# A change to a kernel

A Trainium2 kernel in raw Bass. Each change is traced through the code before it is run; then its result is given, and at the end why.

## The inputs

From the reference program:

~~~python
kernel_name = 'mk_cond_resid_d1_seqx_r2_26c2ff'
_drawn_inputs = setup_inputs
def setup_inputs(seed: int=0):
    np.random.seed(seed)
    _w = jnp.asarray
    def _rec_inputs():
        import jax
        import jax.numpy as jnp
        _rk = jax.random.key(seed)
        x = -0.000125 + 0.9999 * jax.random.normal(jax.random.fold_in(_rk, 1), (32, 512, 512), jnp.float32)
        _lenS = 512 - jax.random.randint(jax.random.fold_in(_rk, 7), (32,), 0, max(1, 512 // 4) + 1, jnp.int32)
        _lenS2 = 512 - jax.random.randint(jax.random.fold_in(_rk, 8), (32,), 0, max(1, 512 // 4) + 1, jnp.int32)
        cond_1024 = -0.00493535 + 1.00056 * jax.random.normal(jax.random.fold_in(_rk, 11), (32, 512), jnp.float32)
        return (x, cond_1024)
    x, cond_1024 = _rec_inputs()
    def _L0_cond_setup():
        import jax, jax.numpy as jnp
        import numpy as np
        import math
        N, T, D, H = (64, 256, 512, 512)
        def lstm_forward(x, h0, Wx, Wh, b):
            Hd = h0.shape[1]
            xW = jnp.einsum('ntd,dg->ntg', x, Wx) + b
            c0 = jnp.zeros_like(h0)
            def step(carry, xw_t):
                prev_h, prev_c = carry
                a = xw_t + prev_h @ Wh
                i = jax.nn.sigmoid(a[:, :Hd])
                f = jax.nn.sigmoid(a[:, Hd:2 * Hd])
                o = jax.nn.sigmoid(a[:, 2 * Hd:3 * Hd])
                g = jnp.tanh(a[:, 3 * Hd:])
                next_c = f * prev_c + i * g
                next_h = o * jnp.tanh(next_c)
                return ((next_h, next_c), next_h)
            (_, _), hs = jax.lax.scan(step, (h0, c0), jnp.swapaxes(xW, 0, 1))
            return jnp.swapaxes(hs, 0, 1)
        key = jax.random.key(seed)
        k1, k2, k3, k4 = jax.random.split(key, 4)
        x = jax.random.normal(k1, (N, T, D), dtype=jnp.float32)
        h0 = jax.random.normal(k2, (N, H), dtype=jnp.float32)
        Wx = jax.random.normal(k3, (D, 4 * H), dtype=jnp.float32) / math.sqrt(D)
        Wh = jax.random.normal(k4, (H, 4 * H), dtype=jnp.float32) / math.sqrt(H)
        b = jnp.zeros((4 * H,), dtype=jnp.float32)
        return {'x': x, 'h0': h0, 'Wx': Wx, 'Wh': Wh, 'b': b}
    _L0_cond_all = _L0_cond_setup()
    _L0_cond_in = {k: v for k, v in _L0_cond_all.items() if k in ('Wx', 'Wh', 'b')}
    del _L0_cond_all
    return {'x': x, 'cond_1024': cond_1024, 'L0_cond_Wx': _L0_cond_in['Wx'], 'L0_cond_Wh': _L0_cond_in['Wh'], 'L0_cond_b': _L0_cond_in['b']}
def setup_inputs(seed=0):
    import zlib
    import numpy as np
    out = dict(_drawn_inputs(seed))
    spreads = {'L0_cond_b': (0.0, 0.1)}
    factors = {}
    for name, (base, spread) in spreads.items():
        noise = np.random.default_rng([zlib.crc32(name.encode()), seed]).standard_normal(out[name].shape)
        drawn = base * np.exp(spread * noise) if base else spread * noise
        out[name] = jnp.asarray(drawn.astype(out[name].dtype))
    for name, factor in factors.items():
        out[name] = (out[name] * factor).astype(out[name].dtype)
    return out
~~~

## The kernel

This version passes the check below.

~~~python
from contextlib import ExitStack
import numpy as np
import concourse.bass as bass
from concourse import mybir
F32 = mybir.dt.float32
F32R = mybir.dt.float32r
F16 = mybir.dt.float16
I32 = mybir.dt.int32
ALU = mybir.AluOpType
ACT = mybir.ActivationFunctionType
AX = mybir.AxisListType
def lstm_residual(nc, x, h0, Wx, Wh, bias, out):
    B, T, D = x.shape
    H = h0.shape[1]
    G = 4 * H
    P = 128
    NJ = H // P
    C = P
    NCH = D // P
    L = 32
    ZW = 4 * C
    TB = P // B
    NB = T // TB
    BODY = 2
    MANT = 23
    EXP_ONE = 127
    TOP = 14
    H_TOP = 12
    LOW_FIELD = EXP_ONE - 30
    ctx = ExitStack()
    with ctx:
        def sb(name, shape, dt=F32):
            return ctx.enter_context(nc.sbuf_tensor(name, shape, dt))
        def bank(name):
            return ctx.enter_context(nc.psum_tensor(name, [P, 512], F32))
        def sem(name):
            return ctx.enter_context(nc.semaphore(name))
        wx_hi = sb("wx_hi", [P, NCH, G], F16)
        wx_lo = sb("wx_lo", [P, NCH, G], F16)
        wh_hi = sb("wh_hi", [P, NCH, G], F16)
        wh_lo = sb("wh_lo", [P, NCH, G], F16)
        wx_raw = sb("wx_raw", [P, NCH, G])
        wh_raw = sb("wh_raw", [P, NCH, G])
        bias_bc = sb("bias_bc", [P, ZW])
        x_in = sb("x_in", [P, 2, TB, C])
        x_T = sb("x_T", [P, NCH, TB, B])
        x_hi = sb("x_hi", [P, 2, NCH, TB * B], F16)
        x_lo = sb("x_lo", [P, 2, NCH, TB * B], F16)
        x_scaled = sb("x_scaled", [P, NCH * TB * B])
        x_res = sb("x_res", [P, 2, TB, C])
        y = sb("y", [P, 2, TB, C])
        h0_in = sb("h0_in", [P, C])
        h0_T = sb("h0_T", [P, NCH, B])
        zx = sb("zx", [P, ZW])
        act = sb("act", [P, ZW])
        fc = sb("fc", [P, C])
        ig = sb("ig", [P, C])
        c = sb("c", [P, C])
        tanh_c = sb("tanh_c", [P, C])
        h32 = sb("h32", [P, 2, C])
        h_hi = sb("h_hi", [P, C], F16)
        h_lo = sb("h_lo", [P, C], F16)
        hT_hi = sb("hT_hi", [P, NCH, B], F16)
        hT_lo = sb("hT_lo", [P, NCH, B], F16)
        wmax4 = sb("wmax4", [P, 2, NCH])
        wmax = sb("wmax", [P, 2])
        wmax_all = sb("wmax_all", [P, 2])
        wfield = sb("wfield", [P, 2], I32)
        wfield_c = sb("wfield_c", [P, 2], I32)
        w_scale = sb("w_scale", [P, 2], I32)
        zs_of_x = sb("zs_of_x", [P, 1])
        zs_of_h = sb("zs_of_h", [P, 1])
        scale_mul = sb("scale_mul", [P, 3], I32)
        scale_add = sb("scale_add", [P, 3], I32)
        xmax = sb("xmax", [P, 1])
        xmax_all = sb("xmax_all", [P, 1])
        xfield = sb("xfield", [P, 1], I32)
        xfield_n = sb("xfield_n", [P, 1], I32)
        zs = sb("zs", [P, 1], I32)
        scales = sb("scales", [P, 2, 3], I32)
        Z = [bank(f"Z{s}") for s in range(TB)]
        wx_loaded = [sem(f"wx_loaded{ch}") for ch in range(NCH)]
        wh_loaded = [sem(f"wh_loaded{ch}") for ch in range(NCH)]
        bias_loaded = sem("bias_loaded")
        h0_loaded = sem("h0_loaded")
        x_loaded = [sem("x_loaded0"), sem("x_loaded1")]
        res_loaded = [sem("res_loaded0"), sem("res_loaded1")]
        y_stored = [sem("y_stored0"), sem("y_stored1")]
        wx_hi_cut = sem("wx_hi_cut")
        wx_lo_cut = sem("wx_lo_cut")
        wh_hi_cut = sem("wh_hi_cut")
        wh_lo_cut = sem("wh_lo_cut")
        wmax4_done = sem("wmax4_done")
        wmax_done = sem("wmax_done")
        wmax_shared = sem("wmax_shared")
        wfield_done = sem("wfield_done")
        wfield_c_done = sem("wfield_c_done")
        w_scale_done = sem("w_scale_done")
        tables_done = sem("tables_done")
        h0_turned = sem("h0_turned")
        c_cleared = sem("c_cleared")
        xmax_done = sem("xmax_done")
        xmax_shared = sem("xmax_shared")
        xfield_done = sem("xfield_done")
        xfield_n_done = sem("xfield_n_done")
        zs_done = sem("zs_done")
        scales_done = sem("scales_done")
        x_turned = sem("x_turned")
        x_scaled_done = sem("x_scaled_done")
        xmax_seen = sem("xmax_seen")
        scales_seen = sem("scales_seen")
        x_hi_cut = sem("x_hi_cut")
        x_lo_cut = sem("x_lo_cut")
        xpart_done = sem("xpart_done")
        z_done = sem("z_done")
        zx_done = sem("zx_done")
        sig_done = sem("sig_done")
        tanh_g_done = sem("tanh_g_done")
        ig_done = sem("ig_done")
        c_done = sem("c_done")
        tanh_c_done = sem("tanh_c_done")
        h_hi_done = sem("h_hi_done")
        hT_hi_done = sem("hT_hi_done")
        h32_done = sem("h32_done")
        h_lo_done = sem("h_lo_done")
        hT_lo_done = sem("hT_lo_done")
        y_done = sem("y_done")
        x_view = x.rearrange("b t (j c) -> j b t c", j=NJ)
        out_view = out.rearrange("b t (j c) -> j b t c", j=NJ)
        wx_view = Wx.rearrange("(j ch l) g -> ch j l g", j=NJ, ch=NCH)
        wh_view = Wh.rearrange("(j ch l) g -> ch j l g", j=NJ, ch=NCH)
        bias_view = bias.rearrange("(g j c) -> j g c", g=4, j=NJ)
        h0_view = h0.rearrange("b (j c) -> j b c", j=NJ)
        HC = C // 2
        def half(tile, a):
            return tile[:, a * HC:(a + 1) * HC]
        def half_gates(tile, a):
            return tile.rearrange("p (g a c) -> p a g c", g=4, a=2)[:, a]
        def by_tile(w):
            return w.rearrange("p (g j c) -> p j g c", g=4, j=NJ)
        def as_tiles(w):
            return w.rearrange("p (j g c) -> p j g c", g=4, j=NJ)
        def x_scale(r):
            return scales[:, r, 0:1].bitcast(F32)
        def h_scale(r):
            return scales[:, r, 1:2].bitcast(F32)
        def z_unscale(r):
            return scales[:, r, 2:3].bitcast(F32)
        def started(value):
            return not isinstance(value, int) or value > 0
        def run_blocks(engine, block):
            def body(i, static):
                for r in range(BODY):
                    n = i * BODY + r
                    block(i, n, r, (lambda k, n=n: n + k < NB) if static else (lambda k: True))
            last = NB // BODY
            body(0, True)
            with engine.Fori(1, last - 2) as i:
                body(i, False)
            body(last - 2, True)
            body(last - 1, True)
        block_ctx = ctx.enter_context(nc.Block())
        @block_ctx.sync
        def _(sp):
            def load_x(n, r):
                for j in range(NJ):
                    sp.dma_start(x_in[L * j:L * j + B, r], x_view[j, :, bass.ds(n * TB, TB), :]).then_inc(x_loaded[r], 16)
            def load_res(n, r):
                for j in range(NJ):
                    sp.dma_start(x_res[L * j:L * j + B, r], x_view[j, :, bass.ds(n * TB, TB), :]).then_inc(res_loaded[r], 16)
            load_x(0, 0)
            load_x(1, 1)
            for ch in range(NCH):
                for j in range(NJ):
                    sp.dma_start(wx_raw[L * j:L * j + L, ch], wx_view[ch, j]).then_inc(wx_loaded[ch], 16)
            for j in range(NJ):
                sp.dma_start(h0_in[L * j:L * j + B], h0_view[j]).then_inc(h0_loaded, 16)
            for ch in range(NCH):
                for j in range(NJ):
                    sp.dma_start(wh_raw[L * j:L * j + L, ch], wh_view[ch, j]).then_inc(wh_loaded[ch], 16)
            for j in range(NJ):
                sp.dma_start(bias_bc[L * j:L * j + B].rearrange("p (g c) -> p g c", g=4),
                             bias_view[j].partition_broadcast(B)).then_inc(bias_loaded, 16)
            load_res(0, 0)
            sp.wait_ge(x_turned, 1)
            load_x(2, 0)
            def block(i, n, r, has):
                if has(3):
                    sp.wait_ge(x_turned, n + 2)
                    load_x(n + 3, 1 - r)
                if has(1):
                    if started(n):
                        sp.wait_ge(y_done, n * TB)
                    load_res(n + 1, 1 - r)
                sp.wait_ge(y_done, n * TB + TB)
                for j in range(NJ):
                    sp.dma_start(out_view[j, :, bass.ds(n * TB, TB), :], y[L * j:L * j + B, r]).then_inc(y_stored[r], 16)
            run_blocks(sp, block)
            for r in range(2):
                sp.wait_ge(y_stored[r], 16 * NJ * (NB // 2))
        @block_ctx.tensor
        def _(pe):
            pe.wait_ge(x_turned, 1)
            for ch in range(NCH):
                pe.wait_ge(wx_loaded[ch], 16 * NJ)
                raw = by_tile(wx_raw[:, ch])
                for j in range(NJ):
                    nc.tensor.matmul(Z[0][L * j:L * j + B, :], x_T[:, ch, 0, :], raw[:, j],
                                     start=(ch == 0), stop=False)
            pe.wait_ge(h0_turned, 1)
            for ch in range(NCH):
                pe.wait_ge(wh_loaded[ch], 16 * NJ)
                raw = by_tile(wh_raw[:, ch])
                for j in range(NJ):
                    mm = nc.tensor.matmul(Z[0][L * j:L * j + B, :], h0_T[:, ch, :], raw[:, j],
                                          start=False, stop=(ch == NCH - 1))
            mm.then_inc(z_done, 1)
            def input_part(t, s, r):
                if isinstance(t, int) and t == 1:
                    pe.wait_ge(wx_hi_cut, NCH)
                    pe.wait_ge(wx_lo_cut, NCH)
                if started(t - TB):
                    pe.wait_ge(zx_done, 2 * (t - TB) + 2)
                for ch in range(NCH):
                    for k, (xp, wp) in enumerate(((x_hi, wx_hi), (x_hi, wx_lo), (x_lo, wx_hi))):
                        for j in range(NJ):
                            mm = nc.tensor.matmul(Z[s][L * j:L * j + B, :], xp[:, r, ch, s * B:(s + 1) * B],
                                                  wp[:, ch, j * ZW:(j + 1) * ZW],
                                                  start=(ch == 0 and k == 0), stop=False)
                mm.then_inc(xpart_done, 1)
            def recurrent_part(t, s):
                for part, ht in enumerate((hT_hi, hT_lo)):
                    for ch in range(NCH):
                        if part == 0 and ch % 2 == 0:
                            pe.wait_ge(hT_hi_done, 2 * t - 1 + ch // 2)
                        if part == 1 and ch == 0:
                            pe.wait_ge(hT_lo_done, t)
                        for w in ((wh_hi, wh_lo) if part == 0 else (wh_hi,)):
                            for j in range(NJ):
                                mm = nc.tensor.matmul(Z[s][L * j:L * j + B, :], ht[:, ch, :], w[:, ch, j * ZW:(j + 1) * ZW],
                                                      start=False, stop=(part == 1 and ch == NCH - 1))
                mm.then_inc(z_done, 1)
            def block(i, n, r, has):
                for s in range(TB):
                    t = n * TB + s
                    if isinstance(t, int) and t == 0:
                        pe.wait_ge(x_hi_cut, 1)
                        pe.wait_ge(x_lo_cut, 1)
                    if isinstance(t, int) and t == 1:
                        pe.wait_ge(wh_hi_cut, NCH)
                        pe.wait_ge(wh_lo_cut, NCH)
                    if started(t):
                        recurrent_part(t, s)
                    if s < TB - 1:
                        input_part(t + 1, s + 1, r)
                    elif has(1):
                        pe.wait_ge(x_hi_cut, n + 2)
                        pe.wait_ge(x_lo_cut, n + 2)
                        input_part(t + 1, 0, 1 - r)
            run_blocks(pe, block)
        @block_ctx.scalar
        def _(sc):
            def cut_x_hi(n, r, busy):
                sc.wait_ge(x_turned, n + 1)
                sc.wait_ge(scales_done, n + 1)
                if busy is not None:
                    sc.wait_ge(xpart_done, busy)
                nc.scalar.activation(x_hi[:, r], x_T[:, :, :, :].rearrange("p ch t b -> p ch (t b)"), ACT.Copy,
                                     scale=x_scale(r)).then_inc(x_hi_cut, 1)
            sc.wait_ge(w_scale_done, 1)
            for ch in range(NCH):
                nc.scalar.activation(as_tiles(wx_hi[:, ch]), by_tile(wx_raw[:, ch]), ACT.Copy,
                                     scale=w_scale[:, 0:1].bitcast(F32)).then_inc(wx_hi_cut, 1)
            sc.wait_ge(w_scale_done, 2)
            for ch in range(NCH):
                nc.scalar.activation(as_tiles(wh_hi[:, ch]), by_tile(wh_raw[:, ch]), ACT.Copy,
                                     scale=w_scale[:, 1:2].bitcast(F32)).then_inc(wh_hi_cut, 1)
                if ch == 0:
                    cut_x_hi(0, 0, None)
            def block(i, n, r, has):
                for s in range(TB):
                    t = n * TB + s
                    for a in range(2):
                        sc.wait_ge(zx_done, 2 * t + 1 + a)
                        nc.scalar.activation(half_gates(act, a)[:, 0:3], half_gates(zx, a)[:, 0:3],
                                             ACT.Sigmoid).then_inc(sig_done, 1)
                        nc.scalar.activation(half_gates(act, a)[:, 3], half_gates(zx, a)[:, 3],
                                             ACT.Tanh).then_inc(tanh_g_done, 1)
                    for a in range(2):
                        sc.wait_ge(c_done, 2 * t + 1 + a)
                        nc.scalar.activation(half(tanh_c, a), half(c, a), ACT.Tanh).then_inc(tanh_c_done, 1)
                    if has(1) and s == 1:
                        cut_x_hi(n + 1, 1 - r, n * TB - 1 if started(n) else None)
            run_blocks(sc, block)
        @block_ctx.vector
        def _(v):
            def turn_x(n, r, count):
                v.wait_ge(x_loaded[r], 16 * NJ * count)
                if started(n):
                    v.wait_ge(x_hi_cut, n)
                    v.wait_ge(x_lo_cut, n)
                nc.vector.transpose(x_T[:, :, :, :].rearrange("p ch t b -> p t ch b"),
                                    x_in[:, r].rearrange("p t (ch l) -> p t ch l", ch=NCH)).then_inc(x_turned, 1)
            def max_of_x(n, r, count):
                v.wait_ge(x_loaded[r], 16 * NJ * count)
                if started(n):
                    v.wait_ge(scales_done, n)
                nc.vector.tensor_reduce(xmax[:, :], x_in[:, r].rearrange("p t c -> p (t c)"), AX.X, ALU.max,
                                        apply_absolute_value=True).then_inc(xmax_done, 1)
            def scale_block(n, r):
                v.wait_ge(xmax_shared, n + 1)
                nc.vector.tensor_scalar(xfield[:, :], xmax_all[:, :].bitcast(I32), 255 << MANT, None,
                                        ALU.bitwise_and).then_inc(xfield_done, 1)
                v.wait_ge(xfield_done, n + 1)
                nc.vector.tensor_scalar(xfield_n[:, :], xfield[:, :], float(LOW_FIELD << MANT), -1.0,
                                        ALU.max, ALU.mult).then_inc(xfield_n_done, 1)
                v.wait_ge(xfield_n_done, n + 1)
                nc.vector.tensor_scalar(zs[:, :], xfield_n[:, :], zs_of_x[:, :], zs_of_h[:, :],
                                        ALU.add, ALU.min).then_inc(zs_done, 1)
                v.wait_ge(zs_done, n + 1)
                nc.vector.scalar_tensor_tensor(scales[:, r], scale_mul[:, :], zs[:, :], scale_add[:, :],
                                               ALU.mult, ALU.add).then_inc(scales_done, 1)
            def weight_scale(k):
                for ch in range(NCH):
                    v.wait_ge((wx_loaded, wh_loaded)[k][ch], 16 * NJ)
                    nc.vector.tensor_reduce(wmax4[:, k, ch:ch + 1], (wx_raw, wh_raw)[k][:, ch], AX.X, ALU.max,
                                            apply_absolute_value=True).then_inc(wmax4_done, 1)
                v.wait_ge(wmax4_done, NCH * (k + 1))
                nc.vector.tensor_reduce(wmax[:, k:k + 1], wmax4[:, k], AX.X, ALU.max).then_inc(wmax_done, 1)
                v.wait_ge(wmax_shared, k + 1)
                nc.vector.tensor_scalar(wfield[:, k:k + 1], wmax_all[:, k:k + 1].bitcast(I32), 255 << MANT, None,
                                        ALU.bitwise_and).then_inc(wfield_done, 1)
                v.wait_ge(wfield_done, k + 1)
                nc.vector.tensor_scalar(wfield_c[:, k:k + 1], wfield[:, k:k + 1], float(LOW_FIELD << MANT), None,
                                        ALU.max).then_inc(wfield_c_done, 1)
                v.wait_ge(wfield_c_done, k + 1)
                nc.vector.tensor_scalar(w_scale[:, k:k + 1], wfield_c[:, k:k + 1], -1.0,
                                        float((2 * EXP_ONE + TOP) << MANT), ALU.mult, ALU.add).then_inc(w_scale_done, 1)
            def cut_w_lo(k, ch):
                lo, hi, raw = (wx_lo, wh_lo)[k], (wx_hi, wh_hi)[k], (wx_raw, wh_raw)[k]
                v.wait_ge((wx_hi_cut, wh_hi_cut)[k], ch + 1)
                for j in range(NJ):
                    cut = nc.vector.scalar_tensor_tensor(as_tiles(lo[:, ch])[:, j], by_tile(raw[:, ch])[:, j],
                                                         w_scale[:, k:k + 1].bitcast(F32), as_tiles(hi[:, ch])[:, j],
                                                         ALU.mult, ALU.subtract)
                cut.then_inc((wx_lo_cut, wh_lo_cut)[k], 1)
            def scale_tables():
                v.wait_ge(w_scale_done, 2)
                nc.vector.tensor_scalar(zs_of_x[:, :], w_scale[:, 0:1], float((EXP_ONE + TOP) << MANT), None,
                                        ALU.add).then_inc(tables_done, 1)
                nc.vector.tensor_scalar(zs_of_h[:, :], w_scale[:, 1:2], float(H_TOP << MANT), None,
                                        ALU.add).then_inc(tables_done, 1)
                nc.vector.memset(scale_mul[:, 0:2], 1).then_inc(tables_done, 1)
                nc.vector.memset(scale_mul[:, 2:3], -1).then_inc(tables_done, 1)
                nc.vector.tensor_scalar(scale_add[:, 0:2], w_scale[:, :], -1.0, float(EXP_ONE << MANT),
                                        ALU.mult, ALU.add).then_inc(tables_done, 1)
                nc.vector.memset(scale_add[:, 2:3], (2 * EXP_ONE) << MANT).then_inc(tables_done, 1)
                v.wait_ge(tables_done, 6)
            def prepare():
                nc.vector.memset(c[:, :], 0.0).then_inc(c_cleared, 1)
                max_of_x(0, 0, 1)
                turn_x(0, 0, 1)
                weight_scale(0)
                v.wait_ge(h0_loaded, 16 * NJ)
                nc.vector.transpose(h0_T[:, :, :], h0_in[:, :].rearrange("p (ch l) -> p ch l", ch=NCH)).then_inc(h0_turned, 1)
                for ch in range(NCH):
                    cut_w_lo(0, ch)
                weight_scale(1)
                scale_tables()
                scale_block(0, 0)
                max_of_x(1, 1, 1)
                for ch in range(NCH):
                    cut_w_lo(1, ch)
            def high_part_of_h(t, a, q):
                v.wait_ge(tanh_c_done, 2 * t + 1 + a)
                nc.vector.scalar_tensor_tensor(half(h_hi, a), half_gates(act, a)[:, 2], h_scale(q), half(tanh_c, a),
                                               ALU.mult, ALU.mult).then_inc(h_hi_done, 1)
            def turn_high_part(t, a):
                v.wait_ge(h_hi_done, 2 * t + 1 + a)
                nc.vector.transpose(hT_hi[:, NCH // 2 * a:NCH // 2 * (a + 1), :],
                                    half(h_hi, a).rearrange("p (ch l) -> p ch l", l=L)).then_inc(hT_hi_done, 1)
            def step(t, s, r):
                first = isinstance(t, int) and t == 0
                q = r if s < TB - 1 else 1 - r
                v.wait_ge(z_done, t + 1)
                scale = 1.0 if first else z_unscale(r)
                for a in range(2):
                    nc.vector.scalar_tensor_tensor(half_gates(zx, a), half_gates(Z[s], a), scale,
                                                   half_gates(bias_bc, a), ALU.mult, ALU.add).then_inc(zx_done, 1)
                v.wait_ge(sig_done, 2 * t + 1)
                nc.vector.tensor_tensor(half(fc, 0), half_gates(act, 0)[:, 1], half(c, 0), ALU.mult)
                v.wait_ge(tanh_g_done, 2 * t + 1)
                nc.vector.tensor_tensor(half(ig, 0), half_gates(act, 0)[:, 0], half_gates(act, 0)[:, 3], ALU.mult).then_inc(ig_done, 1)
                v.wait_ge(ig_done, 2 * t + 1)
                nc.vector.tensor_tensor(half(c, 0), half(fc, 0), half(ig, 0), ALU.add).then_inc(c_done, 1)
                v.wait_ge(sig_done, 2 * t + 2)
                nc.vector.tensor_tensor(half(fc, 1), half_gates(act, 1)[:, 1], half(c, 1), ALU.mult)
                v.wait_ge(tanh_g_done, 2 * t + 2)
                nc.vector.tensor_tensor(half(ig, 1), half_gates(act, 1)[:, 0], half_gates(act, 1)[:, 3], ALU.mult).then_inc(ig_done, 1)
                high_part_of_h(t, 0, q)
                v.wait_ge(ig_done, 2 * t + 2)
                nc.vector.tensor_tensor(half(c, 1), half(fc, 1), half(ig, 1), ALU.add).then_inc(c_done, 1)
                turn_high_part(t, 0)
                high_part_of_h(t, 1, q)
                turn_high_part(t, 1)
                if started(t - 1):
                    v.wait_ge(y_done, t - 1)
                nc.vector.tensor_tensor(h32[:, s % 2], act[:, 2 * C:3 * C], tanh_c[:, :], ALU.mult).then_inc(h32_done, 1)
                v.wait_ge(h32_done, t + 1)
                nc.vector.scalar_tensor_tensor(h_lo[:, :], h32[:, s % 2], h_scale(q), h_hi[:, :],
                                               ALU.mult, ALU.subtract).then_inc(h_lo_done, 1)
                v.wait_ge(h_lo_done, t + 1)
                nc.vector.transpose(hT_lo[:, :, :], h_lo[:, :].rearrange("p (ch l) -> p ch l", ch=NCH)).then_inc(hT_lo_done, 1)
            def block(i, n, r, has):
                for s in range(TB):
                    step(n * TB + s, s, r)
                    if has(1) and s == 0:
                        scale_block(n + 1, 1 - r)
                    if has(1) and s == 1:
                        turn_x(n + 1, 1 - r, i + 1 + r)
                    if has(2) and s == 2:
                        max_of_x(n + 2, r, i + 2)
            prepare()
            v.wait_ge(c_cleared, 1)
            v.wait_ge(bias_loaded, 16 * NJ)
            run_blocks(v, block)
        @block_ctx.gpsimd
        def _(pool):
            def share_xmax(n):
                pool.wait_ge(xmax_done, n + 1)
                pool.sem_inc(xmax_seen, 1)
                nc.gpsimd.partition_all_reduce(xmax_all[:, :], xmax[:, :], P, bass.bass_isa.ReduceOp.max).then_inc(xmax_shared, 1)
            def cut_x_lo(n, r):
                pool.wait_ge(x_turned, n + 1)
                pool.wait_ge(scales_done, n + 1)
                pool.sem_inc(scales_seen, 1)
                nc.gpsimd.tensor_scalar(x_scaled[:, :], x_T[:, :, :, :].rearrange("p ch t b -> p (ch t b)"),
                                        x_scale(r), None, ALU.mult).then_inc(x_scaled_done, 1)
                pool.wait_ge(x_scaled_done, n + 1)
                pool.wait_ge(x_hi_cut, n + 1)
                nc.gpsimd.tensor_tensor(x_lo[:, r], x_scaled[:, :].rearrange("p (ch tb) -> p ch tb", ch=NCH),
                                        x_hi[:, r], ALU.subtract).then_inc(x_lo_cut, 1)
            for k in range(2):
                pool.wait_ge(wmax_done, k + 1)
                nc.gpsimd.partition_all_reduce(wmax_all[:, k:k + 1], wmax[:, k:k + 1], P,
                                               bass.bass_isa.ReduceOp.max).then_inc(wmax_shared, 1)
            share_xmax(0)
            cut_x_lo(0, 0)
            share_xmax(1)
            def block(i, n, r, has):
                for s in range(TB):
                    t = n * TB + s
                    pool.wait_ge(h32_done, t + 1)
                    if s == 0:
                        pool.wait_ge(res_loaded[r], (i + 1) * (16 * NJ))
                        if started(i):
                            pool.wait_ge(y_stored[r], i * (16 * NJ))
                    nc.gpsimd.tensor_tensor(y[:, r, s], h32[:, s % 2], x_res[:, r, s], ALU.add).then_inc(y_done, 1)
                    if has(1) and s == 1:
                        cut_x_lo(n + 1, 1 - r)
                    if has(2) and s == 2:
                        share_xmax(n + 2)
            run_blocks(pool, block)
def kernel(x, cond_1024, L0_cond_Wx, L0_cond_Wh, L0_cond_b):
    import concourse.bacc as bacc
    from concourse.bass_utils import run_bass_kernel_spmd
    nc = bacc.Bacc("TRN2", target_bir_lowering=False, num_devices=1)
    given = {"x": x, "h0": cond_1024, "Wx": L0_cond_Wx, "Wh": L0_cond_Wh, "bias": L0_cond_b}
    arrays = {f"in_{name}": np.ascontiguousarray(a) for name, a in given.items()}
    ins = [nc.dram_tensor(name, a.shape, mybir.dt.from_np(a.dtype), kind="ExternalInput").ap()
           for name, a in arrays.items()]
    y = nc.dram_tensor("out_y", arrays["in_x"].shape, F32, kind="ExternalOutput").ap()
    lstm_residual(nc, *ins, y)
    return run_bass_kernel_spmd(nc, [arrays], core_ids=[0]).results[0]["out_y"]
~~~

## The check

Each version is built for the chip and then run in the instruction-level simulator with its race detector on. The run must end, and the outputs must be finite and agree with the reference within bounds. A version can fail by a data race, a semaphore race, a deadlock, NaN or inf, wrong values, a read of memory that it has not written, or a refusal by the build. The simulator fills memory that was never written with NaN and refuses most reads of bytes that still belong to an earlier tile.

## Change 1, to the kernel above

~~~diff
--- before.py
+++ after.py
@@ -51,7 +51,6 @@
         y = sb("y", [P, 2, TB, C])
         h0_in = sb("h0_in", [P, C])
         h0_T = sb("h0_T", [P, NCH, B])
-        zx = sb("zx", [P, ZW])
         act = sb("act", [P, ZW])
         fc = sb("fc", [P, C])
         ig = sb("ig", [P, C])
@@ -70,14 +69,14 @@
         w_scale = sb("w_scale", [P, 2], I32)
         zs_of_x = sb("zs_of_x", [P, 1])
         zs_of_h = sb("zs_of_h", [P, 1])
-        scale_mul = sb("scale_mul", [P, 3], I32)
-        scale_add = sb("scale_add", [P, 3], I32)
+        scale_mul = sb("scale_mul", [P, 4], I32)
+        scale_add = sb("scale_add", [P, 4], I32)
         xmax = sb("xmax", [P, 1])
         xmax_all = sb("xmax_all", [P, 1])
         xfield = sb("xfield", [P, 1], I32)
         xfield_n = sb("xfield_n", [P, 1], I32)
         zs = sb("zs", [P, 1], I32)
-        scales = sb("scales", [P, 2, 3], I32)
+        scales = sb("scales", [P, 2, 4], I32)
         Z = [bank(f"Z{s}") for s in range(TB)]
         wx_loaded = [sem(f"wx_loaded{ch}") for ch in range(NCH)]
         wh_loaded = [sem(f"wh_loaded{ch}") for ch in range(NCH)]
@@ -113,7 +112,8 @@
         x_lo_cut = sem("x_lo_cut")
         xpart_done = sem("xpart_done")
         z_done = sem("z_done")
-        zx_done = sem("zx_done")
+        banks_opened = sem("banks_opened")
+        bias_placed = sem("bias_placed")
         sig_done = sem("sig_done")
         tanh_g_done = sem("tanh_g_done")
         ig_done = sem("ig_done")
@@ -144,8 +144,10 @@
             return scales[:, r, 0:1].bitcast(F32)
         def h_scale(r):
             return scales[:, r, 1:2].bitcast(F32)
+        def z_scale(r):
+            return scales[:, r, 2:3].bitcast(F32)
         def z_unscale(r):
-            return scales[:, r, 2:3].bitcast(F32)
+            return scales[:, r, 3:4].bitcast(F32)
         def started(value):
             return not isinstance(value, int) or value > 0
         def run_blocks(engine, block):
@@ -169,6 +171,9 @@
                 for j in range(NJ):
                     sp.dma_start(x_res[L * j:L * j + B, r], x_view[j, :, bass.ds(n * TB, TB), :]).then_inc(res_loaded[r], 16)
             load_x(0, 0)
+            for j in range(NJ):
+                sp.dma_start(bias_bc[L * j:L * j + B].rearrange("p (g c) -> p g c", g=4),
+                             bias_view[j].partition_broadcast(B)).then_inc(bias_loaded, 16)
             load_x(1, 1)
             for ch in range(NCH):
                 for j in range(NJ):
@@ -178,11 +183,9 @@
             for ch in range(NCH):
                 for j in range(NJ):
                     sp.dma_start(wh_raw[L * j:L * j + L, ch], wh_view[ch, j]).then_inc(wh_loaded[ch], 16)
-            for j in range(NJ):
-                sp.dma_start(bias_bc[L * j:L * j + B].rearrange("p (g c) -> p g c", g=4),
-                             bias_view[j].partition_broadcast(B)).then_inc(bias_loaded, 16)
             load_res(0, 0)
             sp.wait_ge(x_turned, 1)
+            sp.wait_ge(banks_opened, TB)
             load_x(2, 0)
             def block(i, n, r, has):
                 if has(3):
@@ -200,33 +203,36 @@
                 sp.wait_ge(y_stored[r], 16 * NJ * (NB // 2))
         @block_ctx.tensor
         def _(pe):
+            def add(bank, j, lhsT, rhs, last=False):
+                return nc.tensor.matmul(bank[L * j:L * j + B, :], lhsT, rhs, start=False, stop=last, skip_group_check=True)
             pe.wait_ge(x_turned, 1)
+            for s in range(TB):
+                for j in range(NJ):
+                    mm = nc.tensor.matmul(Z[s][L * j:L * j + B, :], x_T[:, 0, 0, :],
+                                          x_in[:, 0].rearrange("p t c -> p (t c)"), start=True, stop=True)
+                mm.then_inc(banks_opened, 1)
+            pe.wait_ge(bias_placed, 1)
             for ch in range(NCH):
                 pe.wait_ge(wx_loaded[ch], 16 * NJ)
                 raw = by_tile(wx_raw[:, ch])
                 for j in range(NJ):
-                    nc.tensor.matmul(Z[0][L * j:L * j + B, :], x_T[:, ch, 0, :], raw[:, j],
-                                     start=(ch == 0), stop=False)
+                    add(Z[0], j, x_T[:, ch, 0, :], raw[:, j])
             pe.wait_ge(h0_turned, 1)
             for ch in range(NCH):
                 pe.wait_ge(wh_loaded[ch], 16 * NJ)
                 raw = by_tile(wh_raw[:, ch])
                 for j in range(NJ):
-                    mm = nc.tensor.matmul(Z[0][L * j:L * j + B, :], h0_T[:, ch, :], raw[:, j],
-                                          start=False, stop=(ch == NCH - 1))
+                    mm = add(Z[0], j, h0_T[:, ch, :], raw[:, j], ch == NCH - 1)
             mm.then_inc(z_done, 1)
             def input_part(t, s, r):
                 if isinstance(t, int) and t == 1:
                     pe.wait_ge(wx_hi_cut, NCH)
                     pe.wait_ge(wx_lo_cut, NCH)
-                if started(t - TB):
-                    pe.wait_ge(zx_done, 2 * (t - TB) + 2)
+                pe.wait_ge(bias_placed, t + 1)
                 for ch in range(NCH):
-                    for k, (xp, wp) in enumerate(((x_hi, wx_hi), (x_hi, wx_lo), (x_lo, wx_hi))):
+                    for xp, wp in ((x_hi, wx_hi), (x_hi, wx_lo), (x_lo, wx_hi)):
                         for j in range(NJ):
-                            mm = nc.tensor.matmul(Z[s][L * j:L * j + B, :], xp[:, r, ch, s * B:(s + 1) * B],
-                                                  wp[:, ch, j * ZW:(j + 1) * ZW],
-                                                  start=(ch == 0 and k == 0), stop=False)
+                            mm = add(Z[s], j, xp[:, r, ch, s * B:(s + 1) * B], wp[:, ch, j * ZW:(j + 1) * ZW])
                 mm.then_inc(xpart_done, 1)
             def recurrent_part(t, s):
                 for part, ht in enumerate((hT_hi, hT_lo)):
@@ -237,8 +243,7 @@
                             pe.wait_ge(hT_lo_done, t)
                         for w in ((wh_hi, wh_lo) if part == 0 else (wh_hi,)):
                             for j in range(NJ):
-                                mm = nc.tensor.matmul(Z[s][L * j:L * j + B, :], ht[:, ch, :], w[:, ch, j * ZW:(j + 1) * ZW],
-                                                      start=False, stop=(part == 1 and ch == NCH - 1))
+                                mm = add(Z[s], j, ht[:, ch, :], w[:, ch, j * ZW:(j + 1) * ZW], part == 1 and ch == NCH - 1)
                 mm.then_inc(z_done, 1)
             def block(i, n, r, has):
                 for s in range(TB):
@@ -267,6 +272,13 @@
                     sc.wait_ge(xpart_done, busy)
                 nc.scalar.activation(x_hi[:, r], x_T[:, :, :, :].rearrange("p ch t b -> p ch (t b)"), ACT.Copy,
                                      scale=x_scale(r)).then_inc(x_hi_cut, 1)
+            def place_bias(t, s, scale):
+                if started(t - TB):
+                    sc.wait_ge(tanh_g_done, 2 * (t - TB) + 2)
+                nc.scalar.activation(Z[s][:, :], bias_bc[:, :], ACT.Copy, scale=scale).then_inc(bias_placed, 1)
+            sc.wait_ge(bias_loaded, 16 * NJ)
+            sc.wait_ge(banks_opened, TB)
+            place_bias(0, 0, 1.0)
             sc.wait_ge(w_scale_done, 1)
             for ch in range(NCH):
                 nc.scalar.activation(as_tiles(wx_hi[:, ch]), by_tile(wx_raw[:, ch]), ACT.Copy,
@@ -277,18 +289,26 @@
                                      scale=w_scale[:, 1:2].bitcast(F32)).then_inc(wh_hi_cut, 1)
                 if ch == 0:
                     cut_x_hi(0, 0, None)
+                    place_bias(1, 1, z_scale(0))
             def block(i, n, r, has):
                 for s in range(TB):
                     t = n * TB + s
+                    scale = 1.0 if isinstance(t, int) and t == 0 else z_unscale(r)
+                    sc.wait_ge(z_done, t + 1)
                     for a in range(2):
-                        sc.wait_ge(zx_done, 2 * t + 1 + a)
-                        nc.scalar.activation(half_gates(act, a)[:, 0:3], half_gates(zx, a)[:, 0:3],
-                                             ACT.Sigmoid).then_inc(sig_done, 1)
-                        nc.scalar.activation(half_gates(act, a)[:, 3], half_gates(zx, a)[:, 3],
-                                             ACT.Tanh).then_inc(tanh_g_done, 1)
+                        nc.scalar.activation(half_gates(act, a)[:, 0:3], half_gates(Z[s], a)[:, 0:3],
+                                             ACT.Sigmoid, scale=scale).then_inc(sig_done, 1)
+                        nc.scalar.activation(half_gates(act, a)[:, 3], half_gates(Z[s], a)[:, 3],
+                                             ACT.Tanh, scale=scale).then_inc(tanh_g_done, 1)
                     for a in range(2):
                         sc.wait_ge(c_done, 2 * t + 1 + a)
                         nc.scalar.activation(half(tanh_c, a), half(c, a), ACT.Tanh).then_inc(tanh_c_done, 1)
+                    if s < TB - 2:
+                        place_bias(t + 2, s + 2, z_scale(r))
+                    elif has(1):
+                        if s == TB - 2:
+                            sc.wait_ge(scales_done, n + 2)
+                        place_bias(t + 2, s + 2 - TB, z_scale(1 - r))
                     if has(1) and s == 1:
                         cut_x_hi(n + 1, 1 - r, n * TB - 1 if started(n) else None)
             run_blocks(sc, block)
@@ -350,12 +370,13 @@
                                         ALU.add).then_inc(tables_done, 1)
                 nc.vector.tensor_scalar(zs_of_h[:, :], w_scale[:, 1:2], float(H_TOP << MANT), None,
                                         ALU.add).then_inc(tables_done, 1)
-                nc.vector.memset(scale_mul[:, 0:2], 1).then_inc(tables_done, 1)
-                nc.vector.memset(scale_mul[:, 2:3], -1).then_inc(tables_done, 1)
+                nc.vector.memset(scale_mul[:, 0:3], 1).then_inc(tables_done, 1)
+                nc.vector.memset(scale_mul[:, 3:4], -1).then_inc(tables_done, 1)
                 nc.vector.tensor_scalar(scale_add[:, 0:2], w_scale[:, :], -1.0, float(EXP_ONE << MANT),
                                         ALU.mult, ALU.add).then_inc(tables_done, 1)
-                nc.vector.memset(scale_add[:, 2:3], (2 * EXP_ONE) << MANT).then_inc(tables_done, 1)
-                v.wait_ge(tables_done, 6)
+                nc.vector.memset(scale_add[:, 2:3], 0).then_inc(tables_done, 1)
+                nc.vector.memset(scale_add[:, 3:4], (2 * EXP_ONE) << MANT).then_inc(tables_done, 1)
+                v.wait_ge(tables_done, 7)
             def prepare():
                 nc.vector.memset(c[:, :], 0.0).then_inc(c_cleared, 1)
                 max_of_x(0, 0, 1)
@@ -380,13 +401,7 @@
                 nc.vector.transpose(hT_hi[:, NCH // 2 * a:NCH // 2 * (a + 1), :],
                                     half(h_hi, a).rearrange("p (ch l) -> p ch l", l=L)).then_inc(hT_hi_done, 1)
             def step(t, s, r):
-                first = isinstance(t, int) and t == 0
                 q = r if s < TB - 1 else 1 - r
-                v.wait_ge(z_done, t + 1)
-                scale = 1.0 if first else z_unscale(r)
-                for a in range(2):
-                    nc.vector.scalar_tensor_tensor(half_gates(zx, a), half_gates(Z[s], a), scale,
-                                                   half_gates(bias_bc, a), ALU.mult, ALU.add).then_inc(zx_done, 1)
                 v.wait_ge(sig_done, 2 * t + 1)
                 nc.vector.tensor_tensor(half(fc, 0), half_gates(act, 0)[:, 1], half(c, 0), ALU.mult)
                 v.wait_ge(tanh_g_done, 2 * t + 1)
@@ -422,7 +437,6 @@
                         max_of_x(n + 2, r, i + 2)
             prepare()
             v.wait_ge(c_cleared, 1)
-            v.wait_ge(bias_loaded, 16 * NJ)
             run_blocks(v, block)
         @block_ctx.gpsimd
         def _(pool):
~~~

### Trace

1. Hunks in order.
- `zx` goes. `scale_mul`, `scale_add` and `scales` widen from 3 to 4 columns.
- `zx_done` goes. `banks_opened` and `bias_placed` arrive.
- `z_scale` is column 2 and `z_unscale` moves to column 3.
- Sync: the bias DMA moves earlier, and `load_x(2, 0)` gains a wait on `banks_opened`.
- Tensor: opening matmuls into Z[0..3]. All others use `start=False`, and waits on `bias_placed` replace `zx_done`.
- Scalar: `place_bias` writes Z. The gate activations read Z directly with a scale.
- Vector: tables get a 0 column and the count becomes 7. The two `zx` instructions and the waits on `z_done` and `bias_loaded` go.

2. Sizes: B=32, T=512, C=128, NCH=NJ=4, ZW=512, TB=4, NB=128. Loop bodies are 0, then 1..61, then 62 and 63.

3. Are the accumulate bits set wherever `start=False` relies on them? The opening matmul writes `Z[s][L * j:L * j + B, :]` from a [128,32] stationary and a [128,512] moving operand: 512 fp32 columns, one whole bank, one quadrant per j. The Trainium skill's PSUM page says `first_mm` clears bits per bank and written quadrant, and a matmul write sets its columns' bits. After 16 matmuls every bit in the four banks is set, and nothing later uses `start=True`. That page also says ScalarE writes neither set nor clear bits, and that a later matmul accumulates onto engine data where the bit is set. The bias therefore survives as a seed, despite the page's advice to seed only 0, which covers clear bits.

4. Who writes the opening operands? `x_turned` 1 follows vector's wait for all 64 increments of `x_loaded[0]`, so x_in[:,0] and x_T are full on 128 partitions. The next writer of x_in[:,0] is `load_x(2, 0)`, held by `sp.wait_ge(banks_opened, TB)`. The next writer of x_T is `turn_x(1)`, after step 0, which needs `sig_done` and hence `z_done` 1. Both are ordered.

5. Is the seed scaled consistently? Column 0 of `scales` is zs + 127<<23 − w_scale, so zs is the field of the x scale times the w scale. Column 2 is 1·zs + 0, and column 3 is −zs + 254<<23, the reciprocal. All are multiples of 2^23, exact in the fp32 ALU. Bias times the product, accumulated, then unscaled before the function gives z + bias. Step 0 uses 1.0 both ways. Magnitudes near 2^29 are finite in fp32. `tables_done` receives 2 + 2 + 1 + 2 = 7, matching the wait.

6. Which slot of `scales` does each bias use? In block n, s=0 and 1 place t+2 in the same block with r; s=2 and 3 place into block n+1 with 1−r. At s=2 the wait is `scales_done` n+2, which is `scale_block(n+1)`'s increment, issued after vector step s=0. `place_bias(1, 1, z_scale(0))` follows `cut_x_hi(0, 0, None)`, which waits `scales_done` 1. In block 127 `has(1)` is false and only s=0,1 place, giving t=510 and 511. Counts run 1..512 with no gap.

7. Can vector overwrite `scales` under scalar's new reads? `scale_block(n+1)` writes slot 1−r after step 4n. Scalar's last reads of that slot as block n−1's are the activations at t=4n−1. Step 4n first waits `sig_done` and `tanh_g_done` for t=4n, increments from later instructions on scalar's strict FIFO, and vector had also waited `tanh_g_done` for 4n−1. The bias placements at t=4n−2 and 4n−1 read slot r instead. No overlap remains.

8. Could bias placement collide with another use of its bank? At step t scalar writes bank (t+2) mod 4, last used for t−2. PE finished there before `z_done` t−1, which scalar awaited, and scalar's own reads carry `tanh_g_done`, awaited at 2(t−2)+2. For target t=4, `started(t - TB)` sees 0 and skips that wait. Does this leave step 0's reads open? By then scalar has passed the `c_done` waits of steps 0 to 2, and vector's step-0 `c_done` itself followed `tanh_g_done` 1 and 2. Covered. Target 5 waits 4, step 1's second half.

9. Could PE enter too early? `input_part(t)` waits `bias_placed` t+1, exactly t's placement. This also covers WAR against reads of t−4, earlier on scalar. During step t scalar reads bank t, PE fills t+1, and scalar places in t+2: different banks. The opening phase is separated by scalar's wait for `banks_opened` 4.

10. What did the removed `zx_done` wait on scalar also protect? `act` at t is overwritten while vector's `h32` of t−1 reads it. Now scalar waits `z_done` t+1; PE's last part waits `hT_lo_done` t, which follows `h32_done` t and the high parts. Closed. Vector's removed `z_done` wait guarded hT_hi and hT_lo against PE reads; scalar's `z_done` wait precedes `sig_done`, so the order is inherited. Vector no longer reads `bias_bc`; scalar waits for all 64 of `bias_loaded`.

11. Does a cycle arise? Start: DMA, `turn_x`, opening matmuls, `place_bias(0)`, raw matmuls, `z_done` 1. Separately `weight_scale(0)` needs only loads and Pool; scalar's `wx_hi` cuts follow, then `weight_scale(1)`, `scale_block(0)`, `cut_x_hi(0)`, `place_bias(1)`, none needing PE beyond the opening. Middle trip t=20: `input_part(21)` needs `bias_placed` 22, issued at scalar step 19, which needs only `z_done` 20. At s=2 the `scales_done` n+2 wait needs step 4n on vector and a Pool reduction started in block n−1; neither depends on this placement. Every counter here has one incrementing engine and grows monotonically.

12. Operands: the Trainium skill permits ScalarE 4-byte PSUM writes and fp32 reads; per-partition [P,1] scale operands are allowed, as `cut_x_hi` uses with Copy. Z slices start on 4-byte boundaries. `scale_mul`, `scale_add` and `scales[:, r]` are all four wide, every column written. The group check is waived by `skip_group_check=True`; the printed lines show no conflict with it.

13. Weighing: no fault survived. The riskiest access is the bias write into a bank that PE then accumulates onto. It is closed by the opening `start=True` matmuls for the bits and `pe.wait_ge(bias_placed, t + 1)` for order. The forecast is a pass, with small doubt left for builder treatment of the waived groups.

Verdict before the run: it passes the check (chance of passing: 88 in 100).

### Result

The version passed the check. It also gave the right result on a Trainium2 chip.

## Why change 1 passed

A near version failed with a data race:

~~~text
RaceCondition: Single-core race (core 0)
WRITE(x_in) without proper synchronization with prior op READ(x_in) which is PE instruction #16, but this WRITE is only synchronized with PE instructions through #0. The current op is SDMA packets on HWDGE queue of SP (qSPDynamicHW) engines 0,1,2,3,4,5,6,7,8,9,10,11,12,13,14,15 (#52 on engine 0).
Prior Instruction I-339 :  PE Matmult out=[dt.float32@Z3_set+49152:[[512, 32], [1, 512]]] in=[dt.float32@x_in_set:[[1024, 128], [1, 512]], dt.float32@x_T_set:[[512, 128], [1, 32]]] start_tensor_calc=True stop_tensor_calc=True tile_size=(128, 32) tile_position=(0, 96)  update:S[banks_opened]++1
[cut]
~~~

From that version to this one:

~~~diff
--- before.py
+++ after.py
@@ -186,4 +186,5 @@
             load_res(0, 0)
             sp.wait_ge(x_turned, 1)
+            sp.wait_ge(banks_opened, TB)
             load_x(2, 0)
             def block(i, n, r, has):
~~~

The change makes the tensor engine a new reader of `x_in[:, 0]`: the sixteen opening matmuls take it as their moving operand. Until then only vector read that slot, so `sp.wait_ge(x_turned, 1)` was enough before `load_x(2, 0)`: `max_of_x(0, 0, 1)` and `turn_x(0, 0, 1)` both stand before that increment on vector. The matmuls themselves start after `x_turned` 1, so that wait cannot order the DMA behind them.

`sp.wait_ge(banks_opened, TB)` does. Each bank's last matmul increments `banks_opened`; the Trainium skill says matmuls start and complete in program order, so 4 means all sixteen reads are over.

The near version lacks only that line. Its message names WRITE(x_in) from the SP queue against a PE matmul into Z3 at `tile_position=(0, 96)`, reading `x_in_set` and carrying `S[banks_opened]++1`: the last opening matmul, s=3 and j=3. The DMA was ordered with PE only through #0.

The values rest on the opening too. By the skill's PSUM page, its `start=True` matmuls leave every column's bit set in all four quadrants, ScalarE writes do not change the bits, and every later matmul uses `start=False`, so the bias is accumulated onto.

The trace in hindsight. The forecast was right. Step 4 names the access that the near version left unordered, the next writer of `x_in[:, 0]`, and quotes the line that closes it; step 3 decides the seed. Step 13 ranks the bias write as riskiest, while the near run broke at step 4's access.

Step 11 is too narrow where it says that scalar step 19 "needs only `z_done` 20": `place_bias` is issued after the `tanh_c` activations, so it also stands behind that step's waits for `c_done` 39 and 40. Vector meets both from scalar's activations of step 19, without this placement, so no cycle arises and the finding stands.

The counts recount: 64 for `x_loaded[0]`, 7 for `tables_done`, 512 placements. The result settles the doubt about `skip_group_check=True`; the chip run gave the right result.

To carry over. When a change gives a second engine a read of a buffer that a DMA refills, check that the refill is ordered behind the completion of that engine's last read, since a wait that only lets the read begin does not order the refill behind it.
